# Moving the delta·u product and the delta remainder of the front stage from GpSimd to the Vector engine, with the high and middle split steps rescheduled earlier

A Trainium2 kernel in raw Bass, reviewed for correctness before it was run.

## The reference

~~~python
import numpy as np
import jax
import jax.numpy as jnp
def _softmax(x, axis=-1):
    return jax.nn.softmax(x, axis=axis)
def _gelu(x):
    return jax.nn.gelu(x, approximate=True)
def _silu(x):
    return jax.nn.silu(x)
def _sigmoid(x):
    return jax.nn.sigmoid(x)
def _layernorm(x, axis=-1, eps=1e-05):
    m = jnp.mean(x, axis=axis, keepdims=True)
    v = jnp.var(x, axis=axis, keepdims=True)
    return (x - m) / jnp.sqrt(v + eps)
def _scatter_add(tgt, idx, src, axis=0):
    return tgt.at[idx].add(src)
def _segment_sum(src, seg, n):
    return jax.ops.segment_sum(src, seg, n)
kernel_name = 'mk_adaln_d1_jaxref_r8_0c657d'
def setup_inputs(seed: int=0):
    np.random.seed(seed)
    _w = jnp.asarray
    def _L0_attn_setup():
        import jax, jax.numpy as jnp
        import numpy as np
        from jax import lax
        B, L, D_MODEL = (2, 256, 128)
        D_INNER, D_STATE, DT_RANK, D_CONV = (256, 16, 64, 4)
        def _silu(v):
            return v * jax.nn.sigmoid(v)
        def _mamba_forward(x, in_proj_w, conv_w, conv_b, x_proj_w, dt_proj_w, dt_proj_b, A_log, D, out_proj_w):
            b, l, _ = x.shape
            xr = jnp.einsum('bld,ed->ble', x, in_proj_w)
            xs, res = jnp.split(xr, 2, axis=-1)
            xc = jnp.transpose(xs, (0, 2, 1))
            xc = lax.conv_general_dilated(xc, conv_w, window_strides=(1,), padding=[(D_CONV - 1, 0)], feature_group_count=D_INNER, dimension_numbers=('NCH', 'OIH', 'NCH')) + conv_b[None, :, None]
            u = _silu(jnp.transpose(xc, (0, 2, 1)))
            A = -jnp.exp(A_log)
            x_dbl = jnp.einsum('bld,ed->ble', u, x_proj_w)
            dt, Bm, Cm = jnp.split(x_dbl, [DT_RANK, DT_RANK + D_STATE], axis=-1)
            delta = jax.nn.softplus(jnp.einsum('blr,dr->bld', dt, dt_proj_w) + dt_proj_b)
            deltaA = jnp.exp(jnp.einsum('bld,dn->bldn', delta, A))
            deltaBu = jnp.einsum('bld,bln,bld->bldn', delta, Bm, u)
            def step(h, inp):
                dA, dBu, c = inp
                h = dA * h + dBu
                y = jnp.einsum('bdn,bn->bd', h, c)
                return (h, y)
            xs_scan = (jnp.transpose(deltaA, (1, 0, 2, 3)), jnp.transpose(deltaBu, (1, 0, 2, 3)), jnp.transpose(Cm, (1, 0, 2)))
            h0 = jnp.zeros((b, D_INNER, D_STATE), u.dtype)
            _, ys = lax.scan(step, h0, xs_scan)
            y = jnp.transpose(ys, (1, 0, 2)) + u * D
            y = y * _silu(res)
            return jnp.einsum('bld,ed->ble', y, out_proj_w)
        key = jax.random.key(seed)
        ks = jax.random.split(key, 10)
        s = 0.02
        A_log = jnp.log(jnp.broadcast_to(jnp.arange(1, D_STATE + 1, dtype=jnp.float32), (D_INNER, D_STATE)))
        return {'x': jax.random.normal(ks[0], (B, L, D_MODEL), jnp.float32), 'in_proj_w': jax.random.normal(ks[1], (2 * D_INNER, D_MODEL), jnp.float32) * s, 'conv_w': jax.random.normal(ks[2], (D_INNER, 1, D_CONV), jnp.float32) * s, 'conv_b': jax.random.normal(ks[3], (D_INNER,), jnp.float32) * s, 'x_proj_w': jax.random.normal(ks[4], (DT_RANK + 2 * D_STATE, D_INNER), jnp.float32) * s, 'dt_proj_w': jax.random.normal(ks[5], (D_INNER, DT_RANK), jnp.float32) * s, 'dt_proj_b': jax.random.normal(ks[6], (D_INNER,), jnp.float32) * s, 'A_log': A_log, 'D': jnp.ones((D_INNER,), jnp.float32), 'out_proj_w': jax.random.normal(ks[7], (D_MODEL, D_INNER), jnp.float32) * s}
    _L0_attn_in = _L0_attn_setup()
    def _L0_ffn_setup():
        import jax, jax.numpy as jnp
        import numpy as np
        B, S, D = (1, 256, 128)
        E, F = (16, 128)
        NG, TKG, K = (4, 2, 4)
        NSH = 2
        SCALE = 2.5
        STD = 0.02
        EPG = E // NG
        def _route(x_flat, router_w, bias):
            logits = x_flat.astype(jnp.float32) @ router_w.T
            scores = jax.nn.sigmoid(logits)
            s = scores + bias[None, :]
            sg = s.reshape(-1, NG, EPG)
            group_score = jax.lax.top_k(sg, 2)[0].sum(-1)
            gidx = jax.lax.top_k(group_score, TKG)[1]
            gmask = jnp.sum(jax.nn.one_hot(gidx, NG, dtype=jnp.float32), axis=1) > 0
            emask = jnp.repeat(gmask, EPG, axis=1)
            masked = jnp.where(emask, s, -1.0)
            topk_idx = jax.lax.top_k(masked, K)[1]
            tw = jnp.take_along_axis(scores, topk_idx, axis=1)
            tw = tw / (tw.sum(-1, keepdims=True) + 1e-20)
            tw = tw * SCALE
            return (topk_idx, tw)
        key = jax.random.key(seed)
        ks = jax.random.split(key, 8)
        return {'hidden_states': jax.random.normal(ks[0], (B, S, D), jnp.float32), 'router_w': jax.random.normal(ks[1], (E, D), jnp.float32) * STD, 'bias': jnp.zeros((E,), jnp.float32), 'gate_w': jax.random.normal(ks[2], (E, D, F), jnp.float32) * STD, 'up_w': jax.random.normal(ks[3], (E, D, F), jnp.float32) * STD, 'down_w': jax.random.normal(ks[4], (E, F, D), jnp.float32) * STD, 'sh_gate_w': jax.random.normal(ks[5], (D, NSH * F), jnp.float32) * STD, 'sh_up_w': jax.random.normal(ks[6], (D, NSH * F), jnp.float32) * STD, 'sh_down_w': jax.random.normal(ks[7], (NSH * F, D), jnp.float32) * STD}
    _L0_ffn_in = _L0_ffn_setup()
    _L0_c = _w((lambda *s: np.random.randn(*s).astype(np.float32) * 0.05)(1, 128))
    _L0_wmod = _w((lambda *s: np.random.randn(*s).astype(np.float32) * 0.05)(128, 6 * 128) * 128 ** (-0.5))
    _d = {'L0_attn_x': _L0_attn_in['x'], 'L0_attn_in_proj_w': _L0_attn_in['in_proj_w'], 'L0_attn_conv_w': _L0_attn_in['conv_w'], 'L0_attn_conv_b': _L0_attn_in['conv_b'], 'L0_attn_x_proj_w': _L0_attn_in['x_proj_w'], 'L0_attn_dt_proj_w': _L0_attn_in['dt_proj_w'], 'L0_attn_dt_proj_b': _L0_attn_in['dt_proj_b'], 'L0_attn_A_log': _L0_attn_in['A_log'], 'L0_attn_D': _L0_attn_in['D'], 'L0_attn_out_proj_w': _L0_attn_in['out_proj_w'], 'L0_ffn_router_w': _L0_ffn_in['router_w'], 'L0_ffn_bias': _L0_ffn_in['bias'], 'L0_ffn_gate_w': _L0_ffn_in['gate_w'], 'L0_ffn_up_w': _L0_ffn_in['up_w'], 'L0_ffn_down_w': _L0_ffn_in['down_w'], 'L0_ffn_sh_gate_w': _L0_ffn_in['sh_gate_w'], 'L0_ffn_sh_up_w': _L0_ffn_in['sh_up_w'], 'L0_ffn_sh_down_w': _L0_ffn_in['sh_down_w'], 'L0_c': _L0_c, 'L0_wmod': _L0_wmod}
    _x0 = _d['L0_attn_x']
    _d['L0_attn_x'] = jax.random.normal(jax.random.fold_in(jax.random.key(seed), 1), (1, 2048, 128), dtype=_x0.dtype)
    del _x0
    return _d
def reference(L0_attn_x, L0_attn_in_proj_w, L0_attn_conv_w, L0_attn_conv_b, L0_attn_x_proj_w, L0_attn_dt_proj_w, L0_attn_dt_proj_b, L0_attn_A_log, L0_attn_D, L0_attn_out_proj_w, L0_ffn_router_w, L0_ffn_bias, L0_ffn_gate_w, L0_ffn_up_w, L0_ffn_down_w, L0_ffn_sh_gate_w, L0_ffn_sh_up_w, L0_ffn_sh_down_w, L0_c, L0_wmod):
    def _L0_attn_ref(x, in_proj_w, conv_w, conv_b, x_proj_w, dt_proj_w, dt_proj_b, A_log, D, out_proj_w):
        import jax, jax.numpy as jnp
        import numpy as np
        from jax import lax
        B, L, D_MODEL = (2, 256, 128)
        D_INNER, D_STATE, DT_RANK, D_CONV = (256, 16, 64, 4)
        def _silu(v):
            return v * jax.nn.sigmoid(v)
        def _mamba_forward(x, in_proj_w, conv_w, conv_b, x_proj_w, dt_proj_w, dt_proj_b, A_log, D, out_proj_w):
            b, l, _ = x.shape
            xr = jnp.einsum('bld,ed->ble', x, in_proj_w)
            xs, res = jnp.split(xr, 2, axis=-1)
            xc = jnp.transpose(xs, (0, 2, 1))
            xc = lax.conv_general_dilated(xc, conv_w, window_strides=(1,), padding=[(D_CONV - 1, 0)], feature_group_count=D_INNER, dimension_numbers=('NCH', 'OIH', 'NCH')) + conv_b[None, :, None]
            u = _silu(jnp.transpose(xc, (0, 2, 1)))
            A = -jnp.exp(A_log)
            x_dbl = jnp.einsum('bld,ed->ble', u, x_proj_w)
            dt, Bm, Cm = jnp.split(x_dbl, [DT_RANK, DT_RANK + D_STATE], axis=-1)
            delta = jax.nn.softplus(jnp.einsum('blr,dr->bld', dt, dt_proj_w) + dt_proj_b)
            deltaA = jnp.exp(jnp.einsum('bld,dn->bldn', delta, A))
            deltaBu = jnp.einsum('bld,bln,bld->bldn', delta, Bm, u)
            def step(h, inp):
                dA, dBu, c = inp
                h = dA * h + dBu
                y = jnp.einsum('bdn,bn->bd', h, c)
                return (h, y)
            xs_scan = (jnp.transpose(deltaA, (1, 0, 2, 3)), jnp.transpose(deltaBu, (1, 0, 2, 3)), jnp.transpose(Cm, (1, 0, 2)))
            h0 = jnp.zeros((b, D_INNER, D_STATE), u.dtype)
            _, ys = lax.scan(step, h0, xs_scan)
            y = jnp.transpose(ys, (1, 0, 2)) + u * D
            y = y * _silu(res)
            return jnp.einsum('bld,ed->ble', y, out_proj_w)
        return _mamba_forward(x, in_proj_w, conv_w, conv_b, x_proj_w, dt_proj_w, dt_proj_b, A_log, D, out_proj_w)
    def _L0_ffn_ref(hidden_states, router_w, bias, gate_w, up_w, down_w, sh_gate_w, sh_up_w, sh_down_w):
        import jax, jax.numpy as jnp
        import numpy as np
        B, S, D = (1, 256, 128)
        E, F = (16, 128)
        NG, TKG, K = (4, 2, 4)
        NSH = 2
        SCALE = 2.5
        STD = 0.02
        EPG = E // NG
        def _route(x_flat, router_w, bias):
            logits = x_flat.astype(jnp.float32) @ router_w.T
            scores = jax.nn.sigmoid(logits)
            s = scores + bias[None, :]
            sg = s.reshape(-1, NG, EPG)
            group_score = jax.lax.top_k(sg, 2)[0].sum(-1)
            gidx = jax.lax.top_k(group_score, TKG)[1]
            gmask = jnp.sum(jax.nn.one_hot(gidx, NG, dtype=jnp.float32), axis=1) > 0
            emask = jnp.repeat(gmask, EPG, axis=1)
            masked = jnp.where(emask, s, -1.0)
            topk_idx = jax.lax.top_k(masked, K)[1]
            tw = jnp.take_along_axis(scores, topk_idx, axis=1)
            tw = tw / (tw.sum(-1, keepdims=True) + 1e-20)
            tw = tw * SCALE
            return (topk_idx, tw)
        x = hidden_states.reshape(-1, D)
        topk_idx, tw = _route(x, router_w, bias)
        combine = (jax.nn.one_hot(topk_idx, E, dtype=tw.dtype) * tw[..., None]).sum(1)
        h = jnp.einsum('td,edf->etf', x, gate_w)
        u = jnp.einsum('td,edf->etf', x, up_w)
        y = jnp.einsum('etf,efd->etd', jax.nn.silu(h) * u, down_w)
        routed = jnp.einsum('etd,te->td', y, combine)
        sh = jax.nn.silu(x @ sh_gate_w) * (x @ sh_up_w) @ sh_down_w
        return (routed + sh).reshape(hidden_states.shape)
    x = L0_attn_x
    mod = (_silu(L0_c) @ L0_wmod).reshape(L0_c.shape[0], 6, 1, -1)
    sa, ca, ga, sb, cb, gb = (mod[:, 0], mod[:, 1], mod[:, 2], mod[:, 3], mod[:, 4], mod[:, 5])
    ga = (2 * (ga >= 0) - 1) * jnp.maximum(jnp.abs(ga), 0.25)
    gb = (2 * (gb >= 0) - 1) * jnp.maximum(jnp.abs(gb), 0.25)
    h = _layernorm(x, axis=-1) * (1 + ca) + sa
    x = x + ga * _L0_attn_ref(h, L0_attn_in_proj_w, L0_attn_conv_w, L0_attn_conv_b, L0_attn_x_proj_w, L0_attn_dt_proj_w, L0_attn_dt_proj_b, L0_attn_A_log, L0_attn_D, L0_attn_out_proj_w)
    h = _layernorm(x, axis=-1) * (1 + cb) + sb
    x = x + gb * _L0_ffn_ref(h, L0_ffn_router_w, L0_ffn_bias, L0_ffn_gate_w, L0_ffn_up_w, L0_ffn_down_w, L0_ffn_sh_gate_w, L0_ffn_sh_up_w, L0_ffn_sh_down_w)
    return x
_drawn_inputs = setup_inputs
def setup_inputs(seed=0):
    import zlib
    import numpy as np
    out = dict(_drawn_inputs(seed))
    spreads = {'L0_attn_D': (1.0, 0.6), 'L0_ffn_bias': (0.0, 0.8)}
    factors = {'L0_attn_in_proj_w': 8.0,
     'L0_attn_conv_w': 8.0,
     'L0_attn_conv_b': 8.0,
     'L0_attn_x_proj_w': 8.0,
     'L0_attn_dt_proj_b': 8.0,
     'L0_attn_A_log': 8.0,
     'L0_attn_out_proj_w': 8.0,
     'L0_ffn_router_w': 8.0,
     'L0_ffn_gate_w': 8.0,
     'L0_ffn_up_w': 8.0,
     'L0_ffn_down_w': 8.0,
     'L0_ffn_sh_gate_w': 8.0,
     'L0_ffn_sh_up_w': 8.0,
     'L0_ffn_sh_down_w': 8.0,
     'L0_c': 8.0,
     'L0_wmod': 8.0}
    for name, (base, spread) in spreads.items():
        noise = np.random.default_rng([zlib.crc32(name.encode()), seed]).standard_normal(out[name].shape)
        drawn = base * np.exp(spread * noise) if base else spread * noise
        out[name] = jnp.asarray(drawn.astype(out[name].dtype))
    for name, factor in factors.items():
        out[name] = (out[name] * factor).astype(out[name].dtype)
    return out
~~~

## The kernel before

This version passed the check below.

Parts that the change does not touch are left out, as marked.

~~~python
P = 128
SEQ, DM = 2048, 128
TOK = 512
CHUNKS = SEQ // TOK
DI, NS, RANK, TAPS = 256, 16, 64, 4
TILES = DI // P
CH = P // NS
GROUPS = DI // CH
QUAD = 32
PARTS = 3
ROWS = PARTS * QUAD
NQ = P // QUAD
NJ = QUAD // CH
BLOCK = NQ
BLOCKS = GROUPS // BLOCK
EXPERTS, SHARED, NG, TOPG, TOPK = 16, 2, 4, 2, 4
EPG = EXPERTS // NG
UNITS = EXPERTS + SHARED
SUB = TOK // P
EPS = 1e-5
ROUTE_SCALE = 2.5
A_RING, H_RING, HC_RING = 8, 8, 8
FRONT_PE = ["mean", "var", "in0", "in1", "dt", "pre0", "pre1", "B", "C"]
FRONT_ACT = ["sq", "lnv", "rstd", "halo", "xs0", "tap0", "xs1", "tap1", "ut0", "ut1", "dt",
             "abs0", "relu0", "abs1", "relu1", "exp0", "one0", "exp1", "one1", "ln0", "ln1",
             "hi_delta", "hi_du", "mid_delta", "mid_du", "B", "C"]
FRONT_DVE = ["xc", "xn", "h", "conv01", "conv02", "conv03", "conv11", "conv12", "conv13", "u0", "u1", "res0", "res1"]
FRONT_POOL = ["log0", "delta0", "log1", "delta1", "du0", "du1", "rem_delta0", "rem_delta1",
              "rem_du0", "lo_delta0", "rem_du1", "lo_delta1", "lo_du0", "lo_du1"]
GATE_PE = ["in2", "in3"]
GATE_ACT = ["tanh0", "tanh1", "skip0", "skip1"]
GATE_DVE = ["z0", "z1"]
MID_PE = ["out", "mean", "var", "logits", "combineT"]
MID_ACT = ["sq", "lnv", "rstd", "explog"]
MID_DVE = ["x2", "xc", "xn", "h", "combine", "hi", "rem", "mid", "midrow", "lo"]
ROUTER_FIRST = 17
ROUTER_STEPS = ROUTER_FIRST + 3 * SUB + 5
LEAD = 4
UNIT_SLOTS = [8, 9] + [14 + k for k in range(EXPERTS)] + [30, 31, 31]
class Steps:
    def __init__(self, sem, names):
        self.sem, self.names = sem, names
    def done(self, chunk, name):
        return chunk * len(self.names) + (self.names.index(name) + 1)
def wait(engine, sem, value):
    if isinstance(value, int) and value <= 0:
        return
    engine.wait_ge(sem, value)
def build(nc, mybir, ExitStack, t):
    F32, BF16 = mybir.dt.float32, mybir.dt.bfloat16
    ALU, ACT, AX = mybir.AluOpType, mybir.ActivationFunctionType, mybir.AxisListType
    ctx = ExitStack()
    with ctx:
        def sb(name, shape, dt=F32):
            return ctx.enter_context(nc.sbuf_tensor(name, shape, dt))
        def sem(name):
            return ctx.enter_context(nc.semaphore(name))
# ... lines 58 to 98 left out
        sp = sb("sp", [P, TILES, 4, TOK])
        parts = sb("parts", [P, 2, PARTS, TILES, TOK], BF16)
        stack = sb("stack", [P, 2, NQ, TILES, TOK], BF16)
        a = sb("a", [P, A_RING, TOK])
# ... lines 103 to 106 left out
        yg = sb("yg", [P, TILES, TOK])
        rem, du, delta = [sp[:, :, k] for k in range(2)], sp[:, :, 2], sp[:, :, 3]
        w_mod = hc[:, 0:2, 0:3 * P]
        x2 = sb("x2", [P, TOK])
# ... lines 111 to 128 left out
        bank = [ctx.enter_context(nc.psum_tensor(f"bank{i}", [P, TOK], F32)) for i in range(8)]
        ps_delta, ps_front, ps_du, ps_y, ps_acc, ps_g, ps_u, ps_cb = bank
        def delta_bank(g):
            return ps_g if g < LEAD and g % 2 else ps_delta
        front_pe = Steps(sem("front_pe"), FRONT_PE)
        front_act = Steps(sem("front_act"), FRONT_ACT)
        front_dve = Steps(sem("front_dve"), FRONT_DVE)
        front_pool = Steps(sem("front_pool"), FRONT_POOL)
        gate_pe = Steps(sem("gate_pe"), GATE_PE)
        gate_act = Steps(sem("gate_act"), GATE_ACT)
# ... lines 139 to 152 left out
        SETUP_DVE = 16
# ... lines 154 to 158 left out
        BIG_LOADS = [(w_gate, "w_gate"), (w_up, "w_up"), (w_down, "w_down")]
        FRONT_LOADS = [(w_in, "w_in"), (w_dt, "w_dt"), (w_B, "w_B"), (w_C, "w_C"), (w_dtp, "w_dtp"), (ones, "ones"),
                       (small, "small"), (A_log, "A_log"), (pick, "pick"), (gather, "gather"), (w_mod, "w_mod"),
                       (cvec[:, 0:1], "cvec")]
        MID_LOADS = [(w_out, "w_out"), (w_router, "w_router"), (r_bias, "r_bias"), (ident, "ident"), (bar, "bar"),
                     (pick_e, "pick_e")]
        with nc.Block() as block:
            @block.sync
            def _(sp_eng):
# ... lines 168 to 176 left out
                def restack(n):
                    ready = [[(front_act, "hi_delta"), (front_act, "mid_delta"), (front_pool, "lo_delta1")],
                             [(front_act, "hi_du"), (front_act, "mid_du"), (front_pool, "lo_du1")]]
                    wait(sp_eng, delta_bc, n * GROUPS)
                    for kind, arrived in enumerate([delta_in, du_in]):
                        for part in range(PARTS):
                            stage, step = ready[kind][part]
                            sp_eng.wait_ge(stage.sem, stage.done(n, step))
                            if kind == 1 and part == 0:
                                wait(sp_eng, du_bc, n * GROUPS)
                            for q in range(NQ):
                                sp_eng.dma_start(stack[QUAD * part:QUAD * (part + 1), kind, q],
                                                 parts[QUAD * q:QUAD * (q + 1), kind, part]).then_inc(arrived, 16)
                def store(f):
                    sp_eng.wait_ge(out_ready, f + 2)
# ... lines 192 to 201 left out
            def _(pe):
                def mm(out, lhsT, rhs, start=True, stop=True):
                    return nc.tensor.matmul(out, lhsT, rhs, start=start, stop=stop)
                def front_mean(n):
                    wait(pe, gate_dve.sem, gate_dve.done(n - 1, "z1"))
                    if isinstance(n, int):
                        pe.wait_ge(x_in, 16 if n == 0 else 32)
                    mm(ps_front[:], ones[:], xcols(n)).then_inc(front_pe.sem, 1)
                def front_var(n):
                    pe.wait_ge(front_dve.sem, front_dve.done(n, "xc"))
                    pe.wait_ge(front_act.sem, front_act.done(n, "sq"))
                    mm(ps_front[:], ones[:], sq1[:]).then_inc(front_pe.sem, 1)
                def front_in(n, m):
                    if m == 0:
                        pe.wait_ge(front_dve.sem, front_dve.done(n, "h"))
                    else:
                        pe.wait_ge(front_act.sem, front_act.done(n, "xs0"))
                    mm(ps_front[:], w_in[:, m * P:(m + 1) * P], h1[:]).then_inc(front_pe.sem, 1)
# ... lines 220 to 223 left out
                def front_dt(n):
                    pe.wait_ge(front_act.sem, front_act.done(n, "xs1"))
                    pe.wait_ge(front_dve.sem, front_dve.done(n, "u1"))
                    from_u(w_dt)
                def front_pre(n, m):
                    pe.wait_ge(front_act.sem, front_act.done(n, "relu0" if m else "dt"))
                    mm(ps_front[:], w_dtp[:, m * P:(m + 1) * P], dt[:]).then_inc(front_pe.sem, 1)
                def front_B(n):
# ... lines 232 to 237 left out
                def gate_in(c, m):
                    if m == 0:
                        pe.wait_ge(front_act.sem, front_act.done(c, "B"))
                    else:
                        pe.wait_ge(gate_dve.sem, gate_dve.done(c, "z0"))
                    mm(ps_front[:], w_in[:, (TILES + m) * P:(TILES + m + 1) * P], h1[:]).then_inc(gate_pe.sem, 1)
# ... lines 244 to 267 left out
                def broadcast_delta(c, g):
                    tile, q, j = tile_of(g)
                    wait(pe, a_ready, c * GROUPS + (g - 1 if 0 < g < LEAD else g))
                    mm(delta_bank(g)[:], pick[0:ROWS, j], stack[0:ROWS, 0, q, tile]).then_inc(delta_bc, 1)
                def broadcast_du(c, g):
# ... lines 273 to 284 left out
                def unit(f, k, scan):
                    if SHARED <= k < UNITS:
                        if k == SHARED:
                            pe.wait_ge(mid_dve.sem, mid_dve.done(f, "lo"))
                            if scan:
                                pe.wait_ge(front_act.sem, front_act.done(f + 1, "C"))
                        else:
                            pe.wait_ge(cb_ready, f * EXPERTS + k - SHARED)
                        mm(ps_cb[:], pick_e[:, k - SHARED], cstack[:]).then_inc(cb_ps, 1)
# ... lines 294 to 301 left out
                    if 1 <= k <= UNITS:
                        if k >= 2:
                            pe.wait_ge(act_ready, f * UNITS + k - 1)
                        mm(ps_u[:], w_up[:, k - 1], h2[:]).then_inc(u_ps, 1)
                def iteration(c, scan=True, ffn=True, front=True):
                    f, n = c - 1, c + 1
                    if scan:
# ... lines 309 to 318 left out
                    for s in range(GROUPS):
# ... lines 320 to 332 left out
                        if ffn:
# ... lines 334 to 341 left out
                            if s == 12:
                                mid_combine(f)
                        if front:
                            if s == 5:
                                front_mean(n)
# ... lines 347 to 362 left out
                        if ffn:
                            for k in units_at(s):
                                unit(f, k, scan)
                        if scan and s % BLOCK == BLOCK - 1 and s >= 2 * BLOCK - 1:
                            add_states(c, s // BLOCK - 1)
                pe.wait_ge(w_a, 16 * len(FRONT_LOADS))
# ... lines 369 to 384 left out
                with pe.Fori(1, CHUNKS - 1) as c:
                    iteration(c)
                iteration(CHUNKS - 1, front=False)
                iteration(CHUNKS, scan=False, front=False)
            @block.scalar
            def _(act):
# ... lines 391 to 394 left out
                def front_sq(n):
                    act.wait_ge(front_dve.sem, front_dve.done(n, "xc"))
                    nc.scalar.activation(sq1[:], xc1[:], ACT.Square).then_inc(front_act.sem, 1)
                def front_rstd(n):
# ... lines 399 to 402 left out
                def front_halo(n):
                    wait(act, front_dve.sem, front_dve.done(n - 1, "conv13"))
                    wait(act, front_act.sem, front_act.done(n - 1, "tap1"))
                    nc.scalar.copy(xs[:, :, 0:TAPS - 1], xs[:, :, TOK:]).then_inc(front_act.sem, 1)
# ... lines 407 to 409 left out
                    nc.scalar.copy(xs[:, m, TAPS - 1:], ps_front[:]).then_inc(front_act.sem, 1)
                    act.wait_ge(front_act.sem, front_act.done(n, f"xs{m}"))
                    nc.scalar.activation(cv[:, m], xs[:, m, 0:TOK], ACT.Identity, scale=conv_wh[:, m, 0:1],
                                         bias=conv_bh[:, m:m + 1]).then_inc(front_act.sem, 1)
                def front_u(n):
                    for m in range(TILES):
                        act.wait_ge(front_dve.sem, front_dve.done(n, f"conv{m}3"))
                        nc.scalar.activation(u[:, m], cv[:, m], ACT.Tanh).then_inc(front_act.sem, 1)
                def front_dt(n):
                    act.wait_ge(front_pe.sem, front_pe.done(n, "dt"))
                    nc.scalar.copy(dt[:], ps_front[:]).then_inc(front_act.sem, 1)
                def front_abs(n, m):
                    if m == 0:
                        wait(act, front_pool.sem, front_pool.done(n - 1, "lo_du1"))
                    act.wait_ge(front_pe.sem, front_pe.done(n, f"pre{m}"))
                    nc.scalar.activation(sp[:, m, 0], ps_front[:], ACT.Abs, bias=dt_b[:, m:m + 1]).then_inc(front_act.sem, 1)
                    nc.scalar.activation(sp[:, m, 3], ps_front[:], ACT.Relu, bias=dt_b[:, m:m + 1]).then_inc(front_act.sem, 1)
                def front_exp(n, m):
                    v_exp, v_one = sp[:, m, 0], sp[:, m, 1]
                    act.wait_ge(front_act.sem, front_act.done(n, f"abs{m}"))
                    nc.scalar.activation(v_exp, v_exp, ACT.Exp, scale=-1.0).then_inc(front_act.sem, 1)
                    act.wait_ge(front_act.sem, front_act.done(n, f"exp{m}"))
                    nc.scalar.activation(v_one, v_exp, ACT.Identity, bias=1.0).then_inc(front_act.sem, 1)
                def front_ln(n):
                    for m in range(TILES):
                        nc.scalar.activation(sp[:, m, 2], sp[:, m, 0], ACT.Ln, bias=1.0).then_inc(front_act.sem, 1)
                def front_high(n, kind):
                    wait(act, (delta_in, du_in)[kind], 16 * PARTS * NQ * n)
                    act.wait_ge(front_pool.sem, front_pool.done(n, ("delta1", "du1")[kind]))
                    nc.scalar.copy(parts[:, kind, 0], (delta, du)[kind]).then_inc(front_act.sem, 1)
                def front_middle(n, kind):
                    act.wait_ge(front_pool.sem, front_pool.done(n, ("rem_delta1", "rem_du1")[kind]))
                    nc.scalar.copy(parts[:, kind, 1], rem[kind]).then_inc(front_act.sem, 1)
                def front_B(n):
                    wait(act, dbu_ready, GROUPS * n)
                    act.wait_ge(front_pe.sem, front_pe.done(n, "B"))
                    nc.scalar.copy(B_bc[:], ps_front[:]).then_inc(front_act.sem, 1)
                def front_C(n):
                    wait(act, hc_ready, GROUPS * n)
                    act.wait_ge(front_pe.sem, front_pe.done(n, "C"))
                    nc.scalar.copy(C_bc[:], ps_cb[:]).then_inc(front_act.sem, 1)
                def gate_tanh(c, m):
                    wait(act, yg_ready, TILES * c)
                    act.wait_ge(gate_pe.sem, gate_pe.done(c, f"in{m + 2}"))
                    nc.scalar.activation(z[:, m], ps_front[:], ACT.Tanh, scale=0.5).then_inc(gate_act.sem, 1)
                def gate_skip(c):
                    wait(act, mid_pe.sem, mid_pe.done(c - 1, "out"))
                    act.wait_ge(front_dve.sem, front_dve.done(c, "u1"))
                    for m in range(TILES):
                        nc.scalar.activation(yg[:, m], u[:, m], ACT.Copy, scale=skip_D[:, m:m + 1]).then_inc(gate_act.sem, 1)
                def mid_sq(f):
                    act.wait_ge(mid_dve.sem, mid_dve.done(f, "xc"))
                    nc.scalar.activation(sq2[:], xc2[:], ACT.Square).then_inc(mid_act.sem, 1)
                def mid_rstd(f):
                    act.wait_ge(mid_pe.sem, mid_pe.done(f, "var"))
                    nc.scalar.activation(sq2[:], ps_acc[:], ACT.Ln, bias=eps[:]).then_inc(mid_act.sem, 1)
                    act.wait_ge(mid_act.sem, mid_act.done(f, "lnv"))
                    nc.scalar.activation(sq2[:], sq2[:], ACT.Exp, scale=-0.5).then_inc(mid_act.sem, 1)
                def mid_exp(f):
                    act.wait_ge(mid_pe.sem, mid_pe.done(f, "logits"))
# ... lines 470 to 487 left out
                def iteration(c, scan=True, ffn=True, front=True):
# ... lines 489 to 492 left out
                    for s in range(GROUPS):
                        if scan and s + LEAD < GROUPS:
                            decay(c, s + LEAD)
                        if s == 0 and scan:
                            front_C(c)
                        if scan:
# ... lines 499 to 506 left out
                                mid_sq(f)
                            if s == 6:
                                ln_exp_set()
                                mid_rstd(f)
                            if s == 8:
                                mid_exp(f)
                        if front:
                            if s == 6:
                                front_sq(n)
                            if s == 7:
                                if not ffn:
                                    ln_exp_set()
                                front_rstd(n)
                                exp_tanh_set()
                            if s == 9:
                                front_halo(n)
                                front_xs(n, 0)
                            if s == 10:
                                front_xs(n, 1)
                            if s == 14:
                                front_u(n)
                            if s == 16:
                                front_dt(n)
                            if s == 17:
                                front_abs(n, 0)
                            if s == 18:
                                front_abs(n, 1)
                                front_exp(n, 0)
                            if s == 22:
                                front_high(n, 0)
                            if s == 24:
                                front_high(n, 1)
                            if s == 26:
                                front_middle(n, 0)
                            if s == 28:
                                front_middle(n, 1)
                        elif s == 7 and ffn:
                            exp_tanh_set()
                        if ffn:
                            for k in units_at(s):
                                unit(f, k)
                        if front and s == 19:
                            front_exp(n, 1)
                            ln_exp_set()
                            front_ln(n)
                            exp_tanh_set()
                    if front:
                        front_B(n)
                exp_tanh_set()
                act.wait_ge(w_a, 16 * len(FRONT_LOADS))
                nc.scalar.activation(cvec[:, 1:2], cvec[:, 0:1], ACT.Exp, scale=-1.0).then_inc(setup_act, 1)
                nc.scalar.activation(A_neg[:], A_log[:], ACT.Exp).then_inc(setup_act, 1)
                act.wait_ge(setup_act, 2)
                nc.scalar.mul(A_neg[:], A_neg[:], -1.0).then_inc(setup_act, 1)
                act.wait_ge(setup_pe, 1)
                nc.scalar.copy(mod[:], ps_acc[:, 0:6]).then_inc(setup_act, 1)
                act.wait_ge(setup_act, 4)
                act.wait_ge(setup_dve, SETUP_DVE)
                ln_exp_set()
                front_sq(0)
                front_rstd(0)
                front_halo(0)
                front_xs(0, 0)
                front_xs(0, 1)
                exp_tanh_set()
                front_u(0)
                ln_exp_set()
                front_dt(0)
                front_abs(0, 0)
                front_abs(0, 1)
                front_exp(0, 0)
                front_exp(0, 1)
                front_ln(0)
                for kind in range(2):
                    front_high(0, kind)
                for kind in range(2):
                    front_middle(0, kind)
                front_B(0)
                exp_tanh_set()
                iteration(0, ffn=False)
                with act.Fori(1, CHUNKS - 1) as c:
                    iteration(c)
                iteration(CHUNKS - 1, front=False)
                iteration(CHUNKS, scan=False, front=False)
            @block.gpsimd
            def _(pool):
                G = nc.gpsimd
                def own(n, step):
                    pool.wait_ge(front_pool.sem, front_pool.done(n, step))
                def front_delta(n, m):
                    v_exp, v_one, v_ln, v_relu = (sp[:, m, k] for k in range(4))
                    pool.wait_ge(front_dve.sem, front_dve.done(n, f"res{m}"))
                    G.tensor_sub(v_ln, v_ln, v_one).then_inc(front_pool.sem, 1)
                    own(n, f"log{m}")
                    G.tensor_add(delta[:, m], v_ln, v_relu).then_inc(front_pool.sem, 1)
                def front_du(n, m):
                    own(n, f"delta{m}")
                    G.tensor_mul(du[:, m], delta[:, m], u[:, m]).then_inc(front_pool.sem, 1)
                def front_rem(n, kind, m):
                    of, name = ((delta, "hi_delta"), (du, "hi_du"))[kind]
                    if m == 0:
                        pool.wait_ge(front_act.sem, front_act.done(n, name))
                    G.tensor_sub(rem[kind][:, m], of[:, m], parts[:, kind, 0, m]).then_inc(front_pool.sem, 1)
                def front_low(n, kind, m):
                    if m == 0:
                        pool.wait_ge(front_act.sem, front_act.done(n, ("mid_delta", "mid_du")[kind]))
                    G.tensor_sub(parts[:, kind, 2, m], rem[kind][:, m], parts[:, kind, 1, m]).then_inc(front_pool.sem, 1)
                def times_C(c, g):
                    pool.wait_ge(h_ready, c * GROUPS + g + 1)
                    wait(pool, y_added, c * BLOCKS + g // BLOCK - 1)
                    G.tensor_mul(hc[:, g % HC_RING], h[:, g % H_RING], C_bc[:]).then_inc(hc_ready, 1)
                def unit(f, k):
                    if not SHARED <= k < UNITS:
                        return
                    pool.wait_ge(sg_ready, f * UNITS + k + 1)
                    pool.wait_ge(cb_ready, f * EXPERTS + k - SHARED + 1)
                    pool.wait_ge(down, f * UNITS + k - 1)
                    G.tensor_mul(sc[:, k % 2], sg[:, k % 2], cb[:, k % 2]).then_inc(sc_ready, 1)
                def iteration(c, scan=True, ffn=True, front=True):
                    f, n = c - 1, c + 1
                    if scan:
                        pool.wait_ge(front_act.sem, front_act.done(c, "C"))
                    for s in range(GROUPS):
                        if ffn:
                            for k in units_at(s):
                                unit(f, k)
                        if scan:
                            times_C(c, s)
                        if front:
                            if s == 20:
                                front_delta(n, 0)
                            if s == 21:
                                front_delta(n, 1)
                            if s in (22, 23):
                                front_du(n, s - 22)
                            if s in (24, 25):
                                front_rem(n, 0, s - 24)
                            if s in (26, 27):
                                front_rem(n, 1, s - 26)
                                front_low(n, 0, s - 26)
                            if s in (28, 29):
                                front_low(n, 1, s - 28)
                front_delta(0, 0)
                front_delta(0, 1)
                for m in range(TILES):
                    front_du(0, m)
                for m in range(TILES):
                    front_rem(0, 0, m)
                for m in range(TILES):
                    front_rem(0, 1, m)
                    front_low(0, 0, m)
                for m in range(TILES):
                    front_low(0, 1, m)
                iteration(0, ffn=False)
                with pool.Fori(1, CHUNKS - 1) as c:
                    iteration(c)
                iteration(CHUNKS - 1, front=False)
                iteration(CHUNKS, scan=False, front=False)
            @block.vector
            def _(dve):
                V = nc.vector
                one_ca, one_cb, ga_half, gb = (scale1[:, k:k + 1] for k in range(4))
                sa, sb_ = mod[:, 0:1], mod[:, 3:4]
                def setup():
                    n = [0]
                    def link(ins):
                        n[0] += 1
                        ins.then_inc(setup_dve, 1)
                        dve.wait_ge(setup_dve, n[0])
                    dve.wait_ge(setup_act, 1)
                    link(V.tensor_scalar(cvec[:, 2:3], cvec[:, 1:2], 1.0, None, ALU.add))
                    link(V.reciprocal(cvec[:, 1:2], cvec[:, 2:3]))
                    link(V.tensor_mul(cvec[:, 3:4], cvec[:, 0:1], cvec[:, 1:2]))
                    V.memset(eps[:], EPS)
                    V.memset(xs[:], 0.0)
                    V.memset(cstack[:], 0.0)
                    link(V.memset(state[:], 0.0))
                    link(V.tensor_scalar(conv_wh[:], conv_w, 0.5, None, ALU.mult))
                    link(V.tensor_scalar(conv_bh[:], conv_b, 0.5, None, ALU.mult))
                    dve.wait_ge(setup_act, 4)
                    link(V.tensor_scalar(one_ca, mod[:, 1:2], 1.0, None, ALU.add))
                    link(V.tensor_scalar(one_cb, mod[:, 4:5], 1.0, None, ALU.add))
                    for dst, k, sign in ((ga_half, 2, 1.0), (gb, 5, 2.0)):
# ... lines 690 to 693 left out
                        if k == 2:
                            link(V.tensor_mul(dst, scale1[:, 6:7], scale1[:, 5:6]))
                        else:
                            V.tensor_mul(dst, scale1[:, 6:7], scale1[:, 5:6]).then_inc(setup_dve, 1)
                    assert n[0] == SETUP_DVE - 1, n
                    dve.wait_ge(setup_dve, SETUP_DVE)
                    dve.sem_inc(out_ready, 1)
                    dve.sem_inc(out_done, 16)
                def f_wait(n, step):
                    dve.wait_ge(front_dve.sem, front_dve.done(n, step))
                def front_xc(n):
                    dve.wait_ge(front_pe.sem, front_pe.done(n, "mean"))
                    V.tensor_sub(xc1[:], xcols(n), ps_front[:]).then_inc(front_dve.sem, 1)
                def front_h(n):
                    dve.wait_ge(front_act.sem, front_act.done(n, "rstd"))
                    V.tensor_mul(xc1[:], xc1[:], sq1[:]).then_inc(front_dve.sem, 1)
                    f_wait(n, "xn")
                    V.tensor_scalar(h1[:], xc1[:], one_ca, sa, ALU.mult, ALU.add).then_inc(front_dve.sem, 1)
                def front_conv(n, m):
                    dve.wait_ge(front_act.sem, front_act.done(n, f"tap{m}"))
                    for k in range(1, TAPS):
                        if k > 1:
                            f_wait(n, f"conv{m}{k - 1}")
                        V.scalar_tensor_tensor(cv[:, m], xs[:, m, k:k + TOK], conv_wh[:, m, k:k + 1], cv[:, m],
                                               ALU.mult, ALU.add).then_inc(front_dve.sem, 1)
                def front_u(n):
                    for m in range(TILES):
                        dve.wait_ge(front_act.sem, front_act.done(n, f"ut{m}"))
                        V.scalar_tensor_tensor(u[:, m], u[:, m], 1.0, cv[:, m], ALU.add, ALU.mult).then_inc(front_dve.sem, 1)
                def front_res(n):
                    for m in range(TILES):
                        v_exp, v_one = sp[:, m, 0], sp[:, m, 1]
                        dve.wait_ge(front_act.sem, front_act.done(n, f"ln{m}"))
                        V.scalar_tensor_tensor(v_one, v_one, 1.0, v_exp, ALU.subtract, ALU.subtract).then_inc(front_dve.sem, 1)
                def gate_z(c, m):
                    dve.wait_ge(gate_act.sem, gate_act.done(c, f"tanh{m}"))
                    V.scalar_tensor_tensor(z[:, m], z[:, m], 1.0, ps_front[:], ALU.add, ALU.mult).then_inc(gate_dve.sem, 1)
                def gate(c, m):
                    dve.wait_ge(y_added, c * BLOCKS + (m + 1) * NJ)
                    dve.wait_ge(gate_act.sem, gate_act.done(c, f"skip{m}"))
                    V.tensor_add(yg[:, m], yg[:, m], ps_y[:]).then_inc(y_read, 1)
                    dve.wait_ge(y_read, c * TILES + m + 1)
                    V.tensor_mul(yg[:, m], yg[:, m], z[:, m]).then_inc(yg_ready, 1)
                def m_wait(f, step):
                    dve.wait_ge(mid_dve.sem, mid_dve.done(f, step))
                def mid_x2(f):
                    dve.wait_ge(mid_pe.sem, mid_pe.done(f, "out"))
                    V.scalar_tensor_tensor(x2[:], ps_acc[:], ga_half, xcols(f), ALU.mult, ALU.add).then_inc(mid_dve.sem, 1)
                def mid_xc(f):
                    dve.wait_ge(mid_pe.sem, mid_pe.done(f, "mean"))
                    m_wait(f, "x2")
                    V.tensor_sub(xc2[:], x2[:], ps_acc[:]).then_inc(mid_dve.sem, 1)
                def mid_h(f):
                    dve.wait_ge(mid_act.sem, mid_act.done(f, "rstd"))
                    V.tensor_mul(xc2[:], xc2[:], sq2[:]).then_inc(mid_dve.sem, 1)
                    m_wait(f, "xn")
                    V.tensor_scalar(h2[:], xc2[:], one_cb, sb_, ALU.mult, ALU.add).then_inc(mid_dve.sem, 1)
                class Router:
                    def __init__(self, f, first):
                        self.f, self.n = f, first
                    def step(self, ins):
                        self.n += 1
                        ins.then_inc(router, 1)
# ... lines 757 to 763 left out
                SG = SUB * NG
# ... lines 765 to 825 left out
                def mid_stack(f):
# ... lines 827 to 829 left out
                    V.tensor_sub(crem[:], ps_acc[0:EXPERTS], cstack[0:EXPERTS]).then_inc(mid_dve.sem, 1)
                    m_wait(f, "rem")
                    V.tensor_copy(cmid[:], crem[:]).then_inc(mid_dve.sem, 1)
                    m_wait(f, "mid")
# ... lines 834 to 852 left out
                def unit(f, k):
# ... lines 854 to 856 left out
                    if 1 <= k <= UNITS:
# ... lines 858 to 861 left out
                        if e >= SHARED:
                            dve.wait_ge(sc_ready, f * EXPERTS + e - SHARED + 1)
                            V.tensor_mul(act_o[:, e % 2], sc[:, e % 2], ps_u[:]).then_inc(act_ready, 1)
                        else:
                            dve.wait_ge(sg_ready, f * UNITS + e + 1)
                            V.scalar_tensor_tensor(act_o[:, e % 2], sg[:, e % 2], 0.5, ps_u[:], ALU.mult, ALU.mult).then_inc(act_ready, 1)
# ... lines 868 to 871 left out
                def iteration(c, scan=True, ffn=True, front=True):
# ... lines 873 to 875 left out
                    for s in range(GROUPS):
# ... lines 877 to 887 left out
                        if ffn:
# ... lines 889 to 891 left out
                                mid_x2(f)
                            if s == 5:
                                mid_xc(f)
                            if s == 7:
                                mid_h(f)
                            if s == 9:
                                route_groups(f)
                            if s in (10, 11):
                                route_ranks(f, 2 * (s - 10))
                            if s == 12:
                                route_weights(f)
                            if s == 13:
                                mid_stack(f)
                            for k in units_at(s - 1):
                                unit(f, k)
                        if front:
                            if s == 6:
                                front_xc(n)
                            if s == 8:
                                front_h(n)
                            if s == 11:
                                front_conv(n, 0)
                            if s == 13:
                                front_conv(n, 1)
                            if s == 15:
                                front_u(n)
                            if s == 20:
                                front_res(n)
                    if ffn:
                        finish(f)
                setup()
                front_xc(0)
                front_h(0)
                front_conv(0, 0)
                front_conv(0, 1)
                front_u(0)
                front_res(0)
                iteration(0, ffn=False)
                with dve.Fori(1, CHUNKS - 1) as c:
                    iteration(c)
                iteration(CHUNKS - 1, front=False)
                iteration(CHUNKS, scan=False, front=False)
def units_at(s):
    return [k for k, at in enumerate(UNIT_SLOTS) if at == s]
def program(nc, args):
    from contextlib import ExitStack
    import concourse.bass as bass
    from concourse import mybir
    build(nc, mybir, ExitStack, {**args, "ds": bass.ds})
def kernel(**inputs):
    import ml_dtypes
    import numpy as np
    import concourse.bacc as bacc
    from concourse import mybir
    from concourse.bass_utils import run_bass_kernel_spmd
    w = {k.replace("L0_", ""): np.asarray(v) for k, v in inputs.items()}
    def tiles(m):
        return m.reshape(-1, P, m.shape[-1]).transpose(1, 0, 2)
    part = np.arange(P)
    f32 = np.float32
    xp = w["attn_x_proj_w"]
    pad = np.zeros((P, DI), f32)
    pad[:RANK] = xp[:RANK]
    dtp = np.zeros((P, DI), f32)
    dtp[:RANK] = w["attn_dt_proj_w"].T
    g = np.arange(GROUPS)
# ... lines 958 to 1002 left out
    for name, a in arrays.items():
        a = np.ascontiguousarray(a)
        feed[f"in_{name}"] = a
        args[name] = nc.dram_tensor(f"in_{name}", a.shape, mybir.dt.from_np(a.dtype), kind="ExternalInput").ap()
    args["out"] = nc.dram_tensor("out_T", (DM, SEQ), mybir.dt.float32, kind="ExternalOutput").ap()
# ... lines 1008 to 1011 left out
~~~

## The change

The change takes four of GpSimd's fourteen elementwise steps per chunk, `du0`, `du1`, `rem_delta0` and `rem_delta1`, and gives them to the Vector engine, which is quicker at two-input elementwise work. The step lists, and the waits that named the moved steps, follow the new owners. With the shorter GpSimd chain, the ScalarE high and middle copies move to slots 22, 23, 24 and 26, after that slot's expert unit. The three-part bf16 split of delta and du is then ready for the restacking DMAs a little sooner.

~~~diff
--- before.py
+++ after.py
@@ -23,11 +23,11 @@
 FRONT_PE = ["mean", "var", "in0", "in1", "dt", "pre0", "pre1", "B", "C"]
 FRONT_ACT = ["sq", "lnv", "rstd", "halo", "xs0", "tap0", "xs1", "tap1", "ut0", "ut1", "dt",
              "abs0", "relu0", "abs1", "relu1", "exp0", "one0", "exp1", "one1", "ln0", "ln1",
              "hi_delta", "hi_du", "mid_delta", "mid_du", "B", "C"]
-FRONT_DVE = ["xc", "xn", "h", "conv01", "conv02", "conv03", "conv11", "conv12", "conv13", "u0", "u1", "res0", "res1"]
-FRONT_POOL = ["log0", "delta0", "log1", "delta1", "du0", "du1", "rem_delta0", "rem_delta1",
-              "rem_du0", "lo_delta0", "rem_du1", "lo_delta1", "lo_du0", "lo_du1"]
+FRONT_DVE = ["xc", "xn", "h", "conv01", "conv02", "conv03", "conv11", "conv12", "conv13", "u0", "u1", "res0", "res1",
+             "du0", "du1", "rem_delta0", "rem_delta1"]
+FRONT_POOL = ["log0", "delta0", "log1", "delta1", "rem_du0", "rem_du1", "lo_delta0", "lo_delta1", "lo_du0", "lo_du1"]
 GATE_PE = ["in2", "in3"]
 GATE_ACT = ["tanh0", "tanh1", "skip0", "skip1"]
 GATE_DVE = ["z0", "z1"]
 MID_PE = ["out", "mean", "var", "logits", "combineT"]
@@ -434,12 +434,18 @@
                     for m in range(TILES):
                         nc.scalar.activation(sp[:, m, 2], sp[:, m, 0], ACT.Ln, bias=1.0).then_inc(front_act.sem, 1)
                 def front_high(n, kind):
                     wait(act, (delta_in, du_in)[kind], 16 * PARTS * NQ * n)
-                    act.wait_ge(front_pool.sem, front_pool.done(n, ("delta1", "du1")[kind]))
+                    if kind == 0:
+                        act.wait_ge(front_pool.sem, front_pool.done(n, "delta1"))
+                    else:
+                        act.wait_ge(front_dve.sem, front_dve.done(n, "du1"))
                     nc.scalar.copy(parts[:, kind, 0], (delta, du)[kind]).then_inc(front_act.sem, 1)
                 def front_middle(n, kind):
-                    act.wait_ge(front_pool.sem, front_pool.done(n, ("rem_delta1", "rem_du1")[kind]))
+                    if kind == 0:
+                        act.wait_ge(front_dve.sem, front_dve.done(n, "rem_delta1"))
+                    else:
+                        act.wait_ge(front_pool.sem, front_pool.done(n, "rem_du1"))
                     nc.scalar.copy(parts[:, kind, 1], rem[kind]).then_inc(front_act.sem, 1)
                 def front_B(n):
                     wait(act, dbu_ready, GROUPS * n)
                     act.wait_ge(front_pe.sem, front_pe.done(n, "B"))
@@ -531,16 +537,8 @@
                                 front_abs(n, 0)
                             if s == 18:
                                 front_abs(n, 1)
                                 front_exp(n, 0)
-                            if s == 22:
-                                front_high(n, 0)
-                            if s == 24:
-                                front_high(n, 1)
-                            if s == 26:
-                                front_middle(n, 0)
-                            if s == 28:
-                                front_middle(n, 1)
                         elif s == 7 and ffn:
                             exp_tanh_set()
                         if ffn:
                             for k in units_at(s):
@@ -549,8 +547,12 @@
                             front_exp(n, 1)
                             ln_exp_set()
                             front_ln(n)
                             exp_tanh_set()
+                        if front and s in (22, 23):
+                            front_high(n, s - 22)
+                        if front and s in (24, 26):
+                            front_middle(n, (s - 24) // 2)
                     if front:
                         front_B(n)
                 exp_tanh_set()
                 act.wait_ge(w_a, 16 * len(FRONT_LOADS))
@@ -598,16 +600,12 @@
                     pool.wait_ge(front_dve.sem, front_dve.done(n, f"res{m}"))
                     G.tensor_sub(v_ln, v_ln, v_one).then_inc(front_pool.sem, 1)
                     own(n, f"log{m}")
                     G.tensor_add(delta[:, m], v_ln, v_relu).then_inc(front_pool.sem, 1)
-                def front_du(n, m):
-                    own(n, f"delta{m}")
-                    G.tensor_mul(du[:, m], delta[:, m], u[:, m]).then_inc(front_pool.sem, 1)
-                def front_rem(n, kind, m):
-                    of, name = ((delta, "hi_delta"), (du, "hi_du"))[kind]
+                def front_rem(n, m):
                     if m == 0:
-                        pool.wait_ge(front_act.sem, front_act.done(n, name))
-                    G.tensor_sub(rem[kind][:, m], of[:, m], parts[:, kind, 0, m]).then_inc(front_pool.sem, 1)
+                        pool.wait_ge(front_act.sem, front_act.done(n, "hi_du"))
+                    G.tensor_sub(rem[1][:, m], du[:, m], parts[:, 1, 0, m]).then_inc(front_pool.sem, 1)
                 def front_low(n, kind, m):
                     if m == 0:
                         pool.wait_ge(front_act.sem, front_act.done(n, ("mid_delta", "mid_du")[kind]))
                     G.tensor_sub(parts[:, kind, 2, m], rem[kind][:, m], parts[:, kind, 1, m]).then_inc(front_pool.sem, 1)
@@ -636,28 +634,22 @@
                             if s == 20:
                                 front_delta(n, 0)
                             if s == 21:
                                 front_delta(n, 1)
-                            if s in (22, 23):
-                                front_du(n, s - 22)
                             if s in (24, 25):
-                                front_rem(n, 0, s - 24)
-                            if s in (26, 27):
-                                front_rem(n, 1, s - 26)
-                                front_low(n, 0, s - 26)
-                            if s in (28, 29):
-                                front_low(n, 1, s - 28)
+                                front_rem(n, s - 24)
+                            if s == 26:
+                                front_low(n, 0, 0)
+                                front_low(n, 0, 1)
+                            if s in (27, 28):
+                                front_low(n, 1, s - 27)
                 front_delta(0, 0)
                 front_delta(0, 1)
                 for m in range(TILES):
-                    front_du(0, m)
-                for m in range(TILES):
-                    front_rem(0, 0, m)
-                for m in range(TILES):
-                    front_rem(0, 1, m)
-                    front_low(0, 0, m)
-                for m in range(TILES):
-                    front_low(0, 1, m)
+                    front_rem(0, m)
+                for kind in range(2):
+                    for m in range(TILES):
+                        front_low(0, kind, m)
                 iteration(0, ffn=False)
                 with pool.Fori(1, CHUNKS - 1) as c:
                     iteration(c)
                 iteration(CHUNKS - 1, front=False)
@@ -724,8 +716,16 @@
                     for m in range(TILES):
                         v_exp, v_one = sp[:, m, 0], sp[:, m, 1]
                         dve.wait_ge(front_act.sem, front_act.done(n, f"ln{m}"))
                         V.scalar_tensor_tensor(v_one, v_one, 1.0, v_exp, ALU.subtract, ALU.subtract).then_inc(front_dve.sem, 1)
+                def front_du(n):
+                    for m in range(TILES):
+                        dve.wait_ge(front_pool.sem, front_pool.done(n, f"delta{m}"))
+                        V.tensor_mul(du[:, m], delta[:, m], u[:, m]).then_inc(front_dve.sem, 1)
+                def front_rem(n):
+                    dve.wait_ge(front_act.sem, front_act.done(n, "hi_delta"))
+                    for m in range(TILES):
+                        V.tensor_sub(rem[0][:, m], delta[:, m], parts[:, 0, 0, m]).then_inc(front_dve.sem, 1)
                 def gate_z(c, m):
                     dve.wait_ge(gate_act.sem, gate_act.done(c, f"tanh{m}"))
                     V.scalar_tensor_tensor(z[:, m], z[:, m], 1.0, ps_front[:], ALU.add, ALU.mult).then_inc(gate_dve.sem, 1)
                 def gate(c, m):
@@ -916,8 +916,12 @@
                             if s == 15:
                                 front_u(n)
                             if s == 20:
                                 front_res(n)
+                            if s == 23:
+                                front_du(n)
+                            if s == 24:
+                                front_rem(n)
                     if ffn:
                         finish(f)
                 setup()
                 front_xc(0)
@@ -925,8 +929,10 @@
                 front_conv(0, 0)
                 front_conv(0, 1)
                 front_u(0)
                 front_res(0)
+                front_du(0)
+                front_rem(0)
                 iteration(0, ffn=False)
                 with dve.Fori(1, CHUNKS - 1) as c:
                     iteration(c)
                 iteration(CHUNKS - 1, front=False)
~~~

## The check

The check is the build for the chip, then a run in the instruction-level simulator with its race detector on. The run must end, and the outputs must be finite and agree with the reference within bounds. The ways it can end:

A. it passes
B. a data race: two accesses to the same memory (SBUF, PSUM or DRAM) that nothing orders, a PSUM bank conflict among them
C. a semaphore race: a wait that different increments can meet, or an increment or clear that is not ordered with a wait and can change what the wait sees
D. deadlock or hang: instructions wait on each other for ever, whether the build finds the cycle, the simulator stops, or the run times out
E. NaN or inf turns up in an output or on the way
F. wrong values: finite, but they differ from the reference by more than the check allows
G. a read of memory that was never written or still holds another tile's data, or an access out of bounds
H. the build refuses the kernel: no space, an operand or instruction that the hardware rules do not allow, or a check of the builder such as low-precision accumulation
I. the chip stops the program with an error

## The review, before the run

**Step counts.** `Steps.done` is right only if each engine issues in list order.
- DVE: `front_res` at s=20, `front_du` at 23, `front_rem` at 24. This matches `res0, res1, du0, du1, rem_delta0, rem_delta1`.
- GpSimd: log0, delta0 (20), log1, delta1 (21), rem_du0/1 (24, 25), lo_delta0/1 (26), lo_du0/1 (27, 28). This matches the ten names, and the prologue has the same order.
- ScalarE: hi_delta, hi_du, mid_delta, mid_du at 22, 23, 24, 26, still ahead of `B`.
- First chunk: `front_pool.done(-1, "lo_du1")` is -10+10 = 0, so it is skipped. `front_dve.done(-1, "conv13")` is negative and also skipped.

**Slots of `sp`** (0 exp/rem_delta, 1 one/rem_du, 2 ln/du, 3 relu/delta).
- Slot 2: DVE `du` overwrites what GpSimd `delta{m}` read. It is ordered by `dve.wait_ge(front_pool.sem, front_pool.done(n, f"delta{m}"))`.
- Slot 0: `rem_delta` overwrites the exp that ScalarE `ln` and DVE `res` read. DVE waits `hi_delta`, which ScalarE issues after `ln1` and after waiting for `delta1`, itself behind `res1`.
- Slot 1: GpSimd `rem_du` waits `hi_du`, and ScalarE issued that after `du1`. The read of DVE's `du` is thus ordered transitively. GpSimd's own `log` read is closed by `own`.
- Slot 3: `hi_delta`, `du` and `rem_delta` only read it.

**Reuse by the next chunk.** ScalarE's abs and relu wait on `lo_du1`, which no longer covers the moved steps by itself, but through GpSimd's earlier waits, such as those for `mid_delta` and `mid_du`. ScalarE has already waited for `du1` in `front_high` and for `rem_delta1` in `front_middle`, so DVE's reads of slot 3 and write of slot 0 are behind it. The same two waits cover `u` (rewritten by the next Tanh) and `parts[:, 0, 0]`.

**DMA side.** GpSimd's write of `parts[:, kind, 2]` follows `mid_delta`/`mid_du`. Those come after ScalarE's `delta_in`/`du_in` waits, so the previous restack has finished reading. `restack` waits by name and all its names survive.

**Deadlock.** This is the least trusted place: new edges tie DVE, ScalarE and GpSimd together at s=22 to 24.
- DVE 23 needs GpSimd 21. GpSimd 21 needs `h_ready` for group 21, `y_added` ≥ 8c+4 (PE at s=19), `res1` from DVE 20, and unit 9. DVE's own unit at s=23 is k=10, e=9, which already waits for that unit's `sc_ready`. The edge adds almost nothing to the existing order.
- ScalarE 23 needs DVE 23. DVE's group 23 uses a decay issued by ScalarE at s=19, and the expert work it needs is at least one slot older.
- DVE 24 needs ScalarE 22, and ScalarE 24 needs DVE 24. `front_high` and `front_middle` now follow that slot's decay and unit, so the other engines are already fed when ScalarE stalls.
- GpSimd 24 needs ScalarE 23; ScalarE 26 needs GpSimd 25; GpSimd 27 needs ScalarE 26. GpSimd 24 also needs `y_added` ≥ 8c+5, from PE 23, and neither DVE 23 nor DVE 24 waits on that.
- The prologue runs delta1, then du1 and hi_delta, hi_du, rem_delta1 and rem_du1, mid_delta, mid_du, low. No step needs a later one.

**Operands and numerics.** Same shapes and fp32 results, and for `rem_delta` a bf16 second input, as before. The arithmetic is fp32 on the same values, all operands start at partition 0, and no PSUM operand is added.

**Residual.** Some DVE scan and ScalarE unit bodies are not shown. One could name a removed GpSimd step, which would stop the build, but none of the visible consumers does. DVE also gains a few loop-dependent wait values. Nothing found contradicts a pass.

Chances: A 0.87, B 0.04, C 0.01, D 0.04, E 0.005, F 0.015, G 0.005, H 0.01, I 0.005

Forecast: A

## The result

The version passed the check.

## Which parts matter

Each of these was run through the same check:

- the change without its part at lines 438 to 542 (from `act.wait_ge(front_pool.sem, front_pool.done(n, ("delta1", "du1")[kind]`) of the kernel before: was refused by the build ("ValueError: 'du1' is not in list /   line 389, in build: @block.scalar /   line 585, in _: front_high(0, kind)")

## Why

The check passed, so no race, hang or wrong value was found. The code shows why the moved steps stay ordered.

**Counts.** `Steps.done` returns chunk times list length plus list position, so each engine must issue its steps in list order.
- DVE now issues 17 per chunk: `front_res` at s=20, `front_du` at 23, `front_rem` at 24. The list ends `res0, res1, du0, du1, rem_delta0, rem_delta1`.
- GpSimd issues 10: four at 20 and 21, `rem_du` at 24 and 25, both `lo_delta` at 26, `lo_du` at 27 and 28.
- The prologues keep the same orders. Calling `front_rem` ahead of `front_du` with the list unchanged would let remainder increments meet the wait for `du1` (not run).

**Slot 2 of `sp`, log then `du`.** DVE overwrites what GpSimd's add read. `dve.wait_ge(front_pool.sem, front_pool.done(n, f"delta{m}"))` puts the write after that add.

**Slot 0, exp then `rem_delta`.** ScalarE's `ln` and DVE's `res` read the exp. DVE waits for `hi_delta`. ScalarE issues that after `ln1` and after its wait for `delta1`, which GpSimd reaches only after `res1`.

**ScalarE's reads.** `hi_du` waits for `front_dve.done(n, "du1")`, and `mid_delta` waits for `front_dve.done(n, "rem_delta1")`. Had `mid_delta` waited for `rem_du1`, the name lookup would still succeed. In the prologue nothing would then place DVE's write of `rem[0]` before the read, because there `rem_du1` follows only `du1` on DVE (not run).

**Next chunk.** Abs and Relu wait for GpSimd's `lo_du1`. DVE's accesses are behind them too, because ScalarE waited for `du1` and `rem_delta1` earlier in its own stream. For `u`, the Tanh waits for `conv{m}3` of the new chunk, a count DVE reaches only after the old `du` steps.

**Waiting cycles.** On the split, the order is `delta1`, then `du1` and `hi_delta`, `hi_du`, `rem_delta1` and `rem_du1`, `mid_delta`, `mid_du`, and the low parts. Each wait points to an earlier member. In the loop, ScalarE's copies come after that slot's decay and unit calls. Putting `front_middle(n, 0)` before `front_high(n, 0)` on ScalarE would close a cycle. ScalarE would wait for `rem_delta1`, DVE's `front_rem` would wait for `hi_delta`, and `hi_delta` would stand later in ScalarE's own stream (not run).

**The part left out.** Without lines 438 to 542, the build stopped with "ValueError: 'du1' is not in list", from `front_high(0, kind)`. The old wait looks up `du1` in `FRONT_POOL`, which no longer holds it. This shows that the old lookup of `du1` cannot stay and that a stale name is refused by the build. It says nothing on whether each wait is strong enough, since that variant never ran.

**Not settled.** No run weakened a single wait, so each edge's necessity rests on reading. The scan and unit bodies are partly left out, so for the full dependency graph the absence of a hang rests on the passing run. Whether the kernel became faster is not shown.

## On a chip

The pass says nothing about time on a chip: by the Trainium skill's SBUF page, a DVE instruction with two SBUF inputs and a GpSimd instruction that reads SBUF block each other on the shared port, and the four moved operations all have two SBUF inputs. The code starts those operands at partition 0, so the different-quadrant hang on the VectorE page does not arise from them. No chip run is shown.

## The review in hindsight

The forecast was right. What decided it was following the four reused slots of `sp` one by one, then asking what covers DVE's accesses once `lo_du1` "no longer covers the moved steps by itself". The answer, that ScalarE had already waited for `du1` and `rem_delta1`, is in `front_high` and `front_middle`.

The residual remark that a leftover use of a removed step name "would stop the build" agrees with the variant that was refused over `du1`.

Two places were thinner than they could have been. The deadlock argument for DVE 23 leans on unit 9's `sc_ready`, but `iteration(0, ffn=False)` has no units. There it must rest on the other terms the review listed: `h_ready`, `y_added` from PE at s=19, and `res1`. For `u`, the review cited the two ScalarE waits, which suffice, although the wait for `conv{m}3` in ScalarE's `front_u` is the more direct cover.

## What to carry to other kernels

When steps move from one engine to another, rebuild both step lists and compare them with issue order, in the prologue as well as the loop. For each buffer the moved step reads or writes, find again what orders its next overwrite, since a wait on the old engine's last step may no longer cover it alone. A step name that has left a list is refused by the build, as the variant here was; a wait on a name that still exists gets no such refusal, so those waits need the closest reading.
